# A change to a kernel

A Trainium2 kernel in Tile. Each change is traced through the code before it is run; then its result is given, and at the end why.

## The inputs

From the reference program:

~~~python
kernel_name = 'mk_recurrent_d1_jaxref_r2_1e5ea2'
~~~

The reference program's inputs, by name, type and shape:

~~~text
L0_attn_x: float32 [16, 1024, 512]
L0_attn_W_el: float32 [512, 24]
L0_attn_b_el: float32 [24]
L0_attn_W_le: float32 [24, 512]
L0_attn_b_le: float32 [512]
L0_ffn_router_w: float32 [8, 512]
L0_ffn_expert_weights: float32 [8, 512, 512]
~~~

## The kernel

This version passes the check below. Parts that the changes do not touch are left out, as marked.

~~~python
import math
from contextlib import ExitStack
import concourse.bass as bass
import concourse.tile as tile
from concourse import mybir
from concourse._compat import with_exitstack
F32 = mybir.dt.float32
BF16 = mybir.dt.bfloat16
U32 = mybir.dt.uint32
U16 = mybir.dt.uint16
I32 = mybir.dt.int32
AF = mybir.ActivationFunctionType
ALU = mybir.AluOpType
AX = mybir.AxisListType
ET = mybir.EngineType
P = 128
PSUM = bass.MemoryType.PSUM
DRAM = bass.MemoryType.DRAM
NPAIR = 28
W0, W1, BIAS, MEAN, SCALE, TOKEN, BITS, META = range(8)
ENTRY = META
# ... lines 22 to 26 left out
def kernel_body(
# ... lines 28 to 38 left out
    out: bass.AP,
):
    nc = tc.nc
    E = x.shape[-1]
    H = E // 2
    NE = expert_w.shape[0]
    L = w_lat.shape[2] - NE
    KC = E // P
    TPT = 4
    BLK = TPT * P
    xf = x.rearrange("b s e -> (b s) e")
    of = out.rearrange("b s e -> (b s) e")
    N = xf.shape[0]
    NT = N // P
    NB = N // BLK
# ... lines 54 to 62 stand in the diff
    SOON = 80
    PARTS_OF = (30, NPURE - 30)
    assert PARTS_OF[0] <= SOON - NREST
    const = ctx.enter_context(tc.tile_pool(name="const", bufs=1))
    bt = ctx.enter_context(tc.tile_pool(name="bt", bufs=1))
    dram = ctx.enter_context(tc.tile_pool(name="dram", bufs=1, space=DRAM))
    lists = dram.tile([NPAIR * N, ENTRY], I32, name="lists")
    yd = dram.tile([N, E], F32, name="yd")
    ed = dram.tile([NITEM * P, E], F32, name="ed")
    ident = const.tile([P, P], F32, name="ident")
    ident_b = const.tile([P, P], BF16, name="ident_b")
    wle3 = const.tile([96, E], BF16, name="wle3")
    w_sb = const.tile([P, NE, KC, E], F32, name="w_sb")
    small = ctx.enter_context(tc.tile_pool(name="small", bufs=3))
    mid = ctx.enter_context(tc.tile_pool(name="mid", bufs=1))
    p1c = ctx.enter_context(tc.tile_pool(name="p1c", bufs=1))
    ps_g = ctx.enter_context(tc.tile_pool(name="ps_g", bufs=2, space=PSUM))
    own = ctx.enter_context(tc.tile_pool(name="own", bufs=1))
    p1 = ExitStack()
    xin = p1.enter_context(tc.tile_pool(name="xin", bufs=5))
# ... lines 83 to 91 stand in the diff
    ones_b = p1c.tile([P, P], BF16, name="ones_b")
    ones_f = p1c.tile([1, P], F32, name="ones_f")
    iota_e = p1c.tile([P, NE], F32, name="iota_e")
    cum = p1c.tile([P, NPAIR], BF16, name="cum")
    tok = p1c.tile([P, NT], I32, name="tok")
    eps = p1c.tile([P, 1], F32, name="eps")
# ... lines 98 to 108 left out
    steplo_r = row_sb[:, NPAIR : 2 * NPAIR]
    stephi_r = row_sb[:, 2 * NPAIR : 3 * NPAIR]
    bel_r = row_sb[:, 3 * NPAIR : 3 * NPAIR + L]
# ... lines 112 to 125 stand in the diff
    ht = sp.tile([TPT * L, TPT * 12], F32, name="ht")
    scales = (2, 4, 8, 16, 32)
    lx = [math.log(sc) for sc in scales]
    NS, HW = len(scales), 2 * E // P
# ... lines 130 to 138 stand in the diff
        nc.scalar.dma_start(
            out=row_sb,
            in_=rows.rearrange("(o n) -> o n", o=1).to_broadcast([P, rows.shape[0]]),
        )
        xts[2] = load_block(2)
# ... lines 144 to 156 stand in the diff
        g.memset(st.own, 0.0)
        for h in range(0, P, P // 2):
            g.memset(st.own[h : h + P // 2, h : h + P // 2], 1.0 / E)
        kf = sp.tile([P, KC + HW], F32, name="kf")
        v.tensor_copy(kf, ki)
        st.wide = sp.tile([P, NS - 1, HW], F32, name="wide")
        st.part = sp.tile([P, NS - 1, HW], F32, name="part")
        for i, sc in enumerate(scales[:-1]):
            n = float(sc * sc)
            v.tensor_scalar(st.wide[:, i, :], kf[:, KC:], n, None, ALU.is_lt)
            v.tensor_scalar(st.part[:, i, :], st.wide[:, i, :], 1.0 / n, None, ALU.mult)
        n = float(NS)
        den = n * sum(x_ * x_ for x_ in lx) - sum(lx) ** 2
        st.slope = sp.tile([P, NS], F32, name="slope")
        for i, x_ in enumerate(lx):
            v.memset(st.slope[:, i : i + 1], -(n * x_ - sum(lx)) / den)
        v.memset(eps, EPS)
        st.kf = kf[:, 0:KC]
    def arguments():
# ... lines 176 to 181 left out
        st.by1 = sp.tile([P, 2, KC], F32, name="by1")
        st.by0 = sp.tile([P, 2, KC], F32, name="by0")
        v.tensor_scalar(st.by1[:, 0, :], ka, 0.5, 1.0, ALU.mult, ALU.add)
        v.tensor_mul(st.by1[:, 1, :], ka, ka)
        v.tensor_scalar(st.by1[:, 1, :], st.by1[:, 1, :], 0.1, 1.0, ALU.mult, ALU.add)
        v.tensor_scalar(st.by0[:, 0, :], ka, -math.pi, None, ALU.add)
        v.tensor_scalar(st.by0[:, 1, :], ka, -1.0, -0.5 * math.pi, ALU.mult, ALU.add)
    def more_constants():
        v, g = nc.vector, nc.gpsimd
        g.iota(tok, pattern=[[BLK, NB], [1, TPT]], base=0, channel_multiplier=TPT)
        g.iota(ti, pattern=[[0, 1]], base=0, channel_multiplier=1)
        g.iota(qi, pattern=[[P, NITEM]], base=0, channel_multiplier=1)
        g.memset(ioff, 0)
        g.memset(ones_b, 1.0)
        g.memset(cum, 0.0)
# ... lines 197 to 202 stand in the diff
        sums = sp.tile([P, NS], F32, name="sums")
        every = head.unsqueeze(1)
        v.tensor_mul(cut, st.part, every.to_broadcast([P, NS - 1, HW]))
        v.tensor_reduce(sums[:, 0 : NS - 1], cut, AX.X, ALU.add)
        v.tensor_reduce(sums[:, NS - 1 :], head, AX.X, ALU.add)
        pm, pn = pys[0][:, 0, 0:NS], pys[1][:, 0, 0:NS]
        nc.tensor.matmul(
            pm[:, 0 : NS - 1], st.all, sums[:, 0 : NS - 1], start=True, stop=True
        )
        nc.tensor.matmul(pm[:, NS - 1 :], st.own, sums[:, NS - 1 :], start=True, stop=True)
        arguments()
        above = sp.tile([P, NS, HW], F32, name="above")
        v.tensor_tensor(
            above, every.to_broadcast([P, NS, HW]),
            pm.unsqueeze(2).to_broadcast([P, NS, HW]), ALU.is_gt,
        )
        v.tensor_mul(above[:, 0 : NS - 1, :], above[:, 0 : NS - 1, :], st.wide)
        cnt = sp.tile([P, NS], F32, name="cnt")
        v.tensor_reduce(cnt, above, AX.X, ALU.add)
# ... lines 222 to 229 stand in the diff
        v.scalar_tensor_tensor(ly, ly, 1.0, st.slope, ALU.mult, ALU.mult, accum_out=dim)
        v.tensor_scalar(dim, dim, 1.0, 2.0, ALU.max, ALU.min)
        d2 = sp.tile([P, 1], F32, name="d2")
        v.tensor_scalar(d2, dim, 0.2, None, ALU.mult)
        arg = sp.tile([P, 2, KC], F32, name="arg")
        v.tensor_scalar(arg, st.by1, d2, dim, ALU.add, ALU.mult)
        v.tensor_add(arg, arg, st.by0)
# ... lines 237 to 314 stand in the diff
            lambda: v.tensor_copy(ht_b, ht),
            lambda: v.tensor_copy(bit_i, bit_r),
            lambda: v.tensor_copy(ident_b, ident),
            lambda: v.tensor_copy(tri_b, tri),
            lambda: v.tensor_copy(base_b, base_r[0:1, :]),
            lambda: v.tensor_copy(tf, ti),
# ... lines 321 to 330 stand in the diff
        for k in (1, 2):
            ops += [
                lambda: v.tensor_sub(wh, wh, term),
                lambda: v.tensor_copy(term, wh),
                lambda k=k: kept(k),
            ]
# ... lines 337 to 344 stand in the diff
    ps_t = p1.enter_context(tc.tile_pool(name="ps_t", bufs=2, space=PSUM))
    ps_y = p1.enter_context(tc.tile_pool(name="ps_y", bufs=2, space=PSUM))
    pys = [ps_y.tile([P, 2, 512], F32, name=f"py{i}", bufs=1) for i in range(2)]
    recs = [p1c.tile([P, 2 * GT, META], F32, name=f"rec{i}") for i in range(4)]
# ... lines 349 to 353 left out
    class Group:
        pass
    groups = [Group() for _ in range(NG)]
# ... lines 357 to 471 stand in the diff
            k.bits = small.tile([P, GT, L], BF16, name="bits", bufs=2)
            nc.vector.tensor_tensor(
                k.bits, k.ex[:, :, 0:L], negb.unsqueeze(1).to_broadcast([P, GT, L]), ALU.is_gt
            )
        def turn_bits(h):
            if h == 0:
                k.bt = small.tile([TPT * L, GT // TPT, P], BF16, name="bt", bufs=2)
            pg = ps_g.tile([P, 512], F32, name="pg")[0 : TPT * L, 0:P]
            nc.tensor.matmul(
                pg, k.bits[:, h : h + TPT, :].rearrange("p j l -> p (j l)"), ident_b, start=True, stop=True
            )
            nc.scalar.copy(k.bt[:, h // TPT, :], pg)
        def syndrome():
            pg = ps_g.tile([P, 512], F32, name="pg")[:, 0 : GT * 12]
            k.pg = pg.rearrange("p (j n) -> p j n", n=12)
# ... lines 487 to 518 left out
    def route(n: int):
        t0, S = rounds[n]
        SN = [P, S, NE]
        st = Group()
        def new(name, shape, dt=F32):
            full = [P, {S: 2 * GT}.get(shape[1], shape[1])] + list(shape[2:])
            made = small.tile(full, dt, name=name, bufs=4 if name == "dst" else 1)
            return made[:, 0 : shape[1]]
        def wide(a):
# ... lines 528 to 530 left out
        def begin():
            s, j = t0 // GT, t0 % GT
            st.ex = groups[s].wide[:, j : j + S]
            st.rec = recs[(t0 // (2 * GT)) % 4][:, t0 % (2 * GT) : t0 % (2 * GT) + S, :]
            st.mx = st.m1 = new("mx", [P, S])
            v.tensor_reduce(st.mx, st.ex[:, :, L:X], AX.X, ALU.max)
            v.tensor_copy(st.rec.bitcast(I32)[:, :, TOKEN], tok[:, t0 : t0 + S])
# ... lines 538 to 541 left out
        def total():
            st.sm = new("sm", [P, S])
            st.den = new("den", [P, S])
            st.ch = small.tile([P, 2, S], F32, name="ch", bufs=1)
            st.wt = small.tile([P, 2, S], F32, name="wt2", bufs=1)
            v.tensor_reduce(st.sm, st.pb, AX.X, ALU.add)
# ... lines 548 to 597 left out
        A = S // 4
        def quads():
            st.q4 = small.tile([P, 4, NPAIR], BF16, name="q4", bufs=1)[:, 0:A]
            o4 = st.oh.rearrange("p (a b) k -> p a b k", b=4)
            two = small.tile([P, 4, 2, NPAIR], BF16, name="q2", bufs=1)[:, 0:A]
# ... lines 603 to 605 left out
            pr = ps_g.tile([P, 512], F32, name="pg")[:, 0 : S * NPAIR]
# ... lines 607 to 638 left out
        def where():
            st.dst = new("dst", [P, S], I32)
            with nc.allow_low_precision("whole numbers"):
                v.tensor_reduce(st.dst, st.pl, AX.X, ALU.add)
# ... lines 643 to 661 left out
        def swap():
            st.lo = new("lo", [P, S])
            v.tensor_tensor(st.lo, st.athot1, st.athot2, ALU.is_gt)
            v.tensor_sub(st.den, st.wt[:, 0, :], st.wt[:, 1, :])
        weights = [
            weigh,
            biases,
            lambda: v.tensor_add(st.rec[:, :, BIAS], st.ch[:, 0, :], st.ch[:, 1, :]),
            swap,
            lambda: v.tensor_mul(st.lo, st.lo, st.den),
            lambda: v.tensor_add(st.rec[:, :, W0], st.wt[:, 1, :], st.lo),
            lambda: v.tensor_sub(st.rec[:, :, W1], st.wt[:, 0, :], st.lo),
        ]
        ranks = [None, place, where]
        ranks += [lambda: scatters.extend(lambda j=j: scatter(j) for j in range(S))]
# ... lines 677 to 686 stand in the diff
    stats = [bt.tile([P, TOKEN, n], F32, name=f"stats{i}") for i, n in enumerate(PARTS_OF)]
    woff = [bt.tile([1, 2 * P], I32, name=f"woff{i}") for i in range(2)]
    qc = bt.tile([P, NITEM], F32, name="qc")
# ... lines 690 to 695 left out
    def floors(to, src, shift):
        nc.vector.tensor_scalar(to, src, shift, 1.0 / P, ALU.add, ALU.mult)
        nc.vector.tensor_scalar(to, to, MAGIC, -MAGIC, ALU.add, ALU.add)
    def whole_ops(part: int):
        k = Group()
        n = PARTS_OF[part]
# ... lines 702 to 705 left out
            k.pc = ps_g.tile([P, 512], F32, name="pg")[0:NPAIR, 0:P]
# ... lines 707 to 713 left out
            k.po = ps_g.tile([P, 512], F32, name="pg")[:, 0 : 2 * NPAIR]
# ... lines 715 to 718 left out
        def where():
            start = mid.tile([P, 2 * NPAIR], F32, name="starts")
            nc.vector.tensor_copy(start, k.po)
            scr = mid.tile([P, NPAIR], F32, name="scr")
            k.at = mid.tile([P, 3], F32, name="at3")
            for i, st_ in enumerate((start[:, NPAIR:], steplo_r, stephi_r)):
                nc.vector.scalar_tensor_tensor(
                    scr, start[:, 0:NPAIR], tf, st_, ALU.is_le, ALU.mult,
                    accum_out=k.at[:, i : i + 1],
                )
            k.idx = mid.tile([P, 1], I32, name="idx")
            nc.vector.tensor_add(k.idx, k.at[:, 0:1], tf)
        def experts():
            k.pi = ps_g.tile([P, 512], F32, name="pg")[0:1, 0 : 2 * P]
# ... lines 733 to 750 left out
        def apart():
            k.tf = mid.tile([P, ENTRY, P], F32, name="ttf")
            nc.vector.tensor_copy(
                k.tf[0:n, 0:TOKEN, :],
                k.tt.bitcast(F32)[0:n, :, 0:TOKEN].rearrange("t c o -> t o c"),
            )
            nc.vector.tensor_copy(
                k.tf[0:n, TOKEN:, :], k.tt[0:n, :, TOKEN:].rearrange("t c o -> t o c")
            )
        def turned():
            k.pt = ps_g.tile([P, 512], F32, name="pg")[:, 0 : ENTRY * n].rearrange(
                "p (o t) -> p o t", o=ENTRY
            )
            for o in range(ENTRY):
                nc.tensor.transpose(k.pt[:, o, :], k.tf[0:n, o, :], ident[0:n, 0:n])
        def kept():
# ... lines 767 to 775 stand in the diff
            nc.tensor.matmul(k.ph, upto_o, md.full, start=True, stop=True)
        def bounded():
            if part == 0:
                md.h = mid.tile([NPAIR, P], F32, name="h")
                nc.vector.tensor_scalar(md.h, k.ph, float(n), None, ALU.min)
            else:
                more = mid.tile([NPAIR, P], F32, name="more")
                nc.vector.tensor_sub(more, k.ph, md.h)
                nc.vector.scalar_tensor_tensor(
                    md.h, more, float(n), md.h, ALU.min, ALU.add
                )
        aside.extend([None, lengths, None, full, None, rows_, None, where, upto, None, bounded])
        aside.extend([experts, None, fetch, None, None, apart, None, turned, None, kept])
    ready = set()
    def rest_b():
        pl = md.pl = ps_g.tile([P, 512], F32, name="pg")[0:NE, 0:P]
# ... lines 792 to 797 left out
        pr = md.pr = ps_g.tile([P, 512], F32, name="pg")[:, 0:NR]
# ... lines 799 to 810 left out
    def item_ends(room):
        starts = first_i.rearrange("p (e k) -> p e k", e=NE)[:, :, 0]
        end = mid.tile([P, NE], F32, name="end")
# ... lines 814 to 851 left out
    def rest_adr(i: int, room, first, past):
# ... lines 853 to 856 left out
        nc.vector.tensor_tensor(
            cmp,
            q.unsqueeze(2).to_broadcast([P, n, NPAIR]),
            first_r.unsqueeze(1).to_broadcast([P, n, NPAIR]),
# ... lines 861 to 863 left out
        nc.vector.tensor_mul(cmp, cmp, step.unsqueeze(1).to_broadcast([P, n, NPAIR]))
        nc.vector.tensor_reduce(jump, cmp, AX.X, ALU.add)
        nc.vector.tensor_add(adr_r[:, i, first:past], jump, q)
        ready.add(("rest", i, first > 0))
    routes, now, aside, thrown = [], [], [], [0]
    lead = Group()
    def lead_x():
        assert ("whole", 0) in ready
# ... lines 872 to 878 stand in the diff
    def lead_turn():
        pt = ps_t.tile([P, KC, P], F32, name="pt")
        for c in range(KC):
            nc.tensor.transpose(pt[:, c, :], lead.xn[:, c * P : (c + 1) * P], ident)
        lead.xt = own.tile([P, KC, P], F32, name="xt0")
        nc.scalar.copy(lead.xt, pt)
    def gather(dst, src, idx, limit):
        nc.gpsimd.indirect_dma_start(
            out=dst,
            out_offset=None,
            in_=src,
            in_offset=bass.IndirectOffsetOnAxis(ap=idx, axis=0),
# ... lines 891 to 893 left out
    def push(queue, n=99):
        for _ in range(n):
# ... lines 896 to 899 left out
            queue.pop(0)
        if queue and queue[0] is None:
            queue.pop(0)
    def throw(n):
        for _ in range(min(n, len(scatters))):
            scatters.pop(0)()
            thrown[0] += 1
    def pass_1():
        scales = []
        def steps(ops, n):
            for _ in range(min(n, len(ops))):
                ops.pop(0)()
        nc.scalar.preload_act_table_set("natural_log_exp_and_others")
        loads()
        constants()
# ... lines 915 to 956 stand in the diff
            push(aside)
            if g == NT - 12:
# ... lines 959 to 966 stand in the diff
    AHEAD_K, AHEAD_X, AHEAD_P, AHEAD_Y, AHEAD_N, AHEAD_T = 11, 8, 4, 5, 6, 3
    BEHIND = 3
    xgp = ctx.enter_context(tc.tile_pool(name="xgp", bufs=14))
    w1 = ctx.enter_context(tc.tile_pool(name="w1", bufs=4))
    w2 = ctx.enter_context(tc.tile_pool(name="w2", bufs=3))
    ps_x = ctx.enter_context(tc.tile_pool(name="ps_x", bufs=1, space=PSUM))
    ps_e = ctx.enter_context(tc.tile_pool(name="ps_e", bufs=4, space=PSUM))
    ps_c = ctx.enter_context(tc.tile_pool(name="ps_c", bufs=1, space=PSUM))
    room = w2.tile([P, 512], F32, name="part0", bufs=2)
    pcs = ps_c.tile([96, 4, P], F32, name="pc")
    class Tile:
        def __init__(self, kind: str, n: int):
            self.kind, self.n = kind, n
    def fetch_tok(k):
        if k.kind == "whole":
            part = int(k.n >= PARTS_OF[0])
            assert ("whole", part) in ready
            t = k.n - part * PARTS_OF[0]
            k.tok = toks[part][:, t : t + 1]
            k.bits = masks[part][:, t : t + 1]
            k.w0, k.w1, k.bias, k.mean, k.scale = (
                stats[part][:, i, t : t + 1] for i in range(TOKEN)
            )
            return
        if k.kind == "item":
            entry = w2.tile([P, ENTRY], I32, name="entry", bufs=16)
            assert ("item", k.n // GI * GI) in ready
            adr = adr_i[:, k.n : k.n + 1]
        else:
            assert ("rest", 0, k.n >= half) in ready
            entry = w2.tile([P, ENTRY], I32, name="rentry", bufs=NREST)
# ... lines 998 to 1004 stand in the diff
        if k is tiles[0]:
            k.x = lead.x
            return
        k.x = xgp.tile([P, E], F32, name="xg")
        gather(k.x, xf, k.tok, N)
    def fetch_y(k):
        if k.kind == "item":
            return
        k.row = w2.tile([P, E], F32, name="yg", bufs=8)
        gather(k.row, yd, k.tok, N)
    def fetch_parts(k):
        if k.kind == "rest":
            k.parts = []
            for h in range(2):
                assert "stored" in ready and ("rest", 1 + h, k.n >= half) in ready
                part = w2.tile([P, E], F32, name=f"part{h}", bufs=2)
                gather(part, ed, adr_r[:, 1 + h, k.n : k.n + 1], NITEM * P)
                k.parts.append(part)
    def normalize(k):
# ... lines 1024 to 1032 stand in the diff
            k.xt = lead.xt
        if k.kind == "rest" or k is tiles[0]:
            return
        pt = ps_x.tile([P, KC * P], F32, name="pt2")
        for c in range(KC):
            nc.tensor.transpose(pt[:, c * P : (c + 1) * P], k.xn[:, c * P : (c + 1) * P], ident)
        k.xt = w1.tile([P, KC, P], F32, name="xt2", bufs=4)
        nc.scalar.copy(k.xt.rearrange("p c t -> p (c t)"), pt)
    def halves(k):
        k.pl = w1.tile([P, 2 * E], U16, name="pl", bufs=2)
        nc.scalar.copy(
            k.pl.rearrange("p (h e) -> p h e", h=2),
            k.xn.bitcast(U16).rearrange("p (e h) -> p h e", h=2),
        )
        k.plt = w1.tile([P, 2 * KC, P], U16, name="plt", bufs=3)
        nc.sync.dma_start_transpose(out=k.plt, in_=k.pl)
    def joined(k):
        k.xt = w1.tile([P, KC, P], F32, name="xt2", bufs=4)
# ... lines 1051 to 1055 left out
    def load_regs(src, i: int):
# ... lines 1057 to 1063 left out
        for n in range(4):
            regs[id(src), i + n] = vals[n]
    def expert(k, h: int):
        if k.kind == "whole":
            part = int(k.n >= PARTS_OF[0])
            src, i = woff[part], h * P + k.n - part * PARTS_OF[0]
        else:
            assert "experts" in ready
            src, i = ioff, k.n
        if (id(src), i) not in regs:
            load_regs(src, i)
        return regs.pop((id(src), i))
# ... lines 1076 to 1089 stand in the diff
            return
        k.b3 = w2.tile([P, 3, 32], BF16, name="b3", bufs=3)
        some = w2.tile([P, 32], I32, name="some", bufs=2)
        nc.vector.tensor_tensor(some, k.bits.to_broadcast([P, 32]), bit_i, ALU.bitwise_and)
        nc.vector.tensor_tensor(
            k.b3,
            some.unsqueeze(1).to_broadcast([P, 3, 32]),
            bit_i.unsqueeze(1).to_broadcast([P, 3, 32]),
            ALU.is_equal,
        )
    def turn_code(k):
        if k.kind == "item":
# ... lines 1102 to 1106 left out
        k.ct = w2.tile([96, P], BF16, name="ct", bufs=4)
        nc.scalar.copy(k.ct, pc)
    def mend(k):
        if k.kind == "item":
            return
        pool, name = (ps_e, "pe") if routes or aside else (ps_g, "pg")
        pw = k.pw = pool.tile([P, E], F32, name=name)
        nc.tensor.matmul(pw, k.ct, wle3, start=True, stop=True)
# ... lines 1115 to 1128 stand in the diff
        return (slice(0, H), slice(H, E)) if k is tiles[-1] else (slice(0, E),)
    def added(k, src):
        for c in parts_of(k):
            nc.vector.scalar_tensor_tensor(
                k.acc[:, c], src[:, c], k.w1, k.acc[:, c], ALU.mult, ALU.add
            )
            nc.scalar.activation(k.acc[:, c], k.acc[:, c], AF.Silu, bias=k.bias)
    def work_on(k, beside):
        if k.kind == "item":
            pe = product(k, 0)
            beside()
            res = w2.tile([P, E], F32, name=f"part{k.n % 2}", bufs=2)
# ... lines 1141 to 1186 left out
    for kind in kinds:
# ... lines 1188 to 1231 left out
    with tc.manual_schedule():
        gone = 0
        for n in range(-AHEAD_K, NTILE + 2):
# ... lines 1235 to 1261 left out
            if n >= 0:
                throw(3)
                if now:
                    now.pop(0)()
# ... lines 1266 to 1275 left out
):
    import numpy as np
    import concourse.bacc as bacc
    from concourse.bass_utils import run_bass_kernel_spmd
# ... lines 1280 to 1289 stand in the diff
    ).split()
    golay_t = np.zeros((24, 12), np.float32)
    golay_t[:12] = [[float(v) for v in r] for r in words]
    golay_t[12:] = np.eye(12)
    golay_4 = np.zeros((96, 48), np.float32)
    for j in range(4):
# ... lines 1296 to 1302 stand in the diff
    pairs = pairs_of(NE)
    dims = 2 * NPAIR + NE + 1
    unit = np.eye(dims)
    n_, h_, c_, one = unit[:NPAIR], unit[NPAIR : 2 * NPAIR], unit[2 * NPAIR : -1], unit[-1]
    whole = [h_[k] - (h_[k - 1] if k else 0.0) for k in range(NPAIR)]
    left = [n_[k] - P * whole[k] for k in range(NPAIR)]
    row_at = [k * float(N) * one + P * whole[k] for k in range(NPAIR)]
    first = [sum(left[:k], 0.0 * one) for k in range(NPAIR)]
# ... lines 1311 to 1313 left out
    starts = [
        P * sum(c_[:e], 0.0 * one) + sum([left[k] for k in segs[e][:i]], 0.0 * one)
# ... lines 1316 to 1345 left out
    base = np.arange(NPAIR) * float(N)
# ... lines 1347 to 1369 left out
        nc.dram_tensor(n, a.shape, mybir.dt.from_np(a.dtype), kind="ExternalInput").ap()
# ... lines 1371 to 1377 left out
~~~

## The check

Each version is built for the chip and then run in the instruction-level simulator with its race detector on. The run must end, and the outputs must be finite and agree with the reference within bounds. A version can fail by a data race, a semaphore race, a deadlock, NaN or inf, wrong values, a read of memory that it has not written, or a refusal by the build. The simulator fills memory that was never written with NaN and refuses most reads of bytes that still belong to an earlier tile. Tile gives a tile its slot at its first write; tiles of one tag take their slots in the order in which the code first writes them, while other ready work may be reordered; a deadlock over slots is found when the kernel is built.

## Change 1, to the kernel above

~~~diff
--- before.py
+++ after.py
@@ -54,9 +54,8 @@
     EPS = 1e-5
     X = L + NE
     Q = E // 4
-    XQ = X + Q
-    WY = 2 * XQ
-    C = X
+    XM = X + 1
+    PW = Q + XM
     NREST = NPAIR - 1
     NPURE = NT - NREST
     NITEM = 2 * NREST + NE - 1
@@ -83,9 +82,7 @@
     front = p1.enter_context(tc.tile_pool(name="front", bufs=2))
     work = p1.enter_context(tc.tile_pool(name="work", bufs=2))
     sp = p1.enter_context(tc.tile_pool(name="sp", bufs=1))
-    cs = sp.tile([P, X + Q], F32, name="cs")
-    cd = sp.tile([P, X + Q], F32, name="cd")
-    cm = sp.tile([P, 2, H + X], F32, name="cm")
+    fw = sp.tile([P, KC, PW], F32, name="fw")
     negb = p1c.tile([P, L], F32, name="negb")
     tri = p1c.tile([P, P], F32, name="tri")
     tri_b = p1c.tile([P, P], BF16, name="tri_b")
@@ -112,14 +109,15 @@
     bit_r = row_sb[:, 3 * NPAIR + L : 3 * NPAIR + L + 32]
     bit_i = p1c.tile([P, 32], I32, name="bit_i")
     ht_b = p1c.tile([TPT * L, TPT * 12], BF16, name="ht_b")
-    def load_block(b: int):
+    def load_block(b: int, parts: int = 1):
         xt = xin.tile([P, TPT, E], F32, name="xt")
-        nc.sync.dma_start(
-            out=xt, in_=xf[b * BLK : (b + 1) * BLK, :].rearrange("(p j) e -> p j e", p=P)
-        )
+        src = xf[b * BLK : (b + 1) * BLK, :].rearrange("(p j) e -> p j e", p=P)
+        n = TPT // parts
+        for j in range(0, TPT, n):
+            nc.sync.dma_start(out=xt[:, j : j + n, :], in_=src[:, j : j + n, :])
         return xt
-    bas = w_sb[:, NE - 2, 0:2, :].rearrange("p a (b n) -> p (a b) n", b=2)
-    gbas = w_sb[:, NE - 2, 2:4, :].rearrange("p a (b n) -> p (a b) n", b=2)
+    bas = w_sb[:, NE - 2, 0, :].rearrange("p (i n) -> p i n", i=KC)
+    gbas = w_sb[:, NE - 2, 1, :].rearrange("p (i n) -> p i n", i=KC)
     wl = w_sb[0:96, NE - 3, 2, :]
     wh = w_sb[0:96, NE - 3, 3, :]
     lat = sp.tile([P, KC, X], F32, name="lat")
@@ -130,9 +128,9 @@
     head = sp.tile([P, HW], F32, name="head")
     def loads():
         nc.sync.dma_start(out=head, in_=xf[0:2, :].rearrange("t (a j) -> (t a) j", j=HW))
-        nc.sync.dma_start(out=bas, in_=basis.rearrange("(c p) n -> p c n", p=P))
+        nc.sync.dma_start(out=bas, in_=basis)
         for b in range(2):
-            xts[b] = load_block(b)
+            xts[b] = load_block(b, 2 - b)
         nc.scalar.dma_start(out=lat, in_=w_lat)
         nc.scalar.dma_start(out=ident, in_=square[:, 0, :])
         nc.scalar.dma_start(out=ht, in_=golay_t)
@@ -144,13 +142,14 @@
         nc.sync.dma_start(out=tri, in_=square[:, 1, :])
         nc.sync.dma_start(out=wl, in_=w_le3)
         nc.sync.dma_start(out=ord_sb, in_=orders)
-        xts[3] = load_block(3)
+        for b in range(3, 5):
+            xts[b] = load_block(b)
     def constants():
         v, g = nc.vector, nc.gpsimd
         ki = sp.tile([P, KC + HW], I32, name="ki")
         g.iota(ki[:, KC:], pattern=[[1, HW]], base=0, channel_multiplier=HW)
-        g.iota(ki[:, 0:2], pattern=[[2, 2]], base=0, channel_multiplier=4)
-        g.iota(ki[:, 2:4], pattern=[[2 * P, 2]], base=1, channel_multiplier=2)
+        g.iota(ki[:, 0:3], pattern=[[1, 3]], base=0, channel_multiplier=2)
+        g.iota(ki[:, 3:4], pattern=[[0, 1]], base=1, channel_multiplier=2)
         st.all = sp.tile([P, P], F32, name="all")
         st.own = sp.tile([P, P], F32, name="own")
         g.memset(st.all, 1.0)
@@ -197,6 +196,11 @@
         g.memset(ones_f, 1.0)
         for e in range(NE):
             g.memset(iota_e[:, e : e + 1], float(e))
+        g.memset(fw[:, 0, PW - 1 :], 1.0 / E)
+        g.memset(fw[:, 1:KC, PW - 1 :], 0.0)
+    def mirrored(to, src, sub: bool):
+        op = nc.vector.tensor_sub if sub else nc.vector.tensor_add
+        op(to, src[..., 0, :], src[..., 1, ::-1])
     def setup():
         v = nc.vector
         cut = sp.tile([P, NS - 1, HW], F32, name="cut")
@@ -222,8 +226,6 @@
         nc.tensor.matmul(pn, st.all, cnt, start=True, stop=True)
         ly = sp.tile([P, NS], F32, name="ly")
         v.tensor_scalar(ly, pn, 1.0, None, ALU.max)
-        for py in pys:
-            v.memset(py[:, 1, X + H : WY], 0.0)
         nc.scalar.activation(ly, ly, AF.Ln)
         nc.scalar.preload_act_table(AF.Sin)
         dim = sp.tile([P, 1], F32, name="dim")
@@ -237,78 +239,46 @@
         sn = sp.tile([P, 2, KC], F32, name="sn")
         nc.scalar.activation(sn, arg, AF.Sin)
         nc.scalar.preload_act_table_set("natural_log_exp_and_others")
-        wp = sp.tile([P, 2, X], F32, name="wp")
+        two = sp.tile([P, 2, 2, X], F32, name="two")
         wt = sp.tile([P, KC, X], F32, name="wt")
-        v.tensor_add(wp, lat[:, 0:2, :], lat[:, 2:4, :])
-        v.tensor_sub(wt[:, 2:4, :], lat[:, 0:2, :], lat[:, 2:4, :])
-        total(0)
+        v.tensor_add(two[:, 0], lat[:, 0:2, :], lat[:, 2:4, :])
+        v.tensor_sub(two[:, 1], lat[:, 0:2, :], lat[:, 2:4, :])
+        v.tensor_add(wt[:, 0:2, :], two[:, :, 0, :], two[:, :, 1, :])
+        v.tensor_sub(wt[:, 2:4, :], two[:, :, 0, :], two[:, :, 1, :])
+        for i in range(2):
+            fold(0, i, slice(0, 2))
         gain = sp.tile([P, KC], F32, name="gain")
         v.tensor_mul(gain, sn[:, 0, :], sn[:, 1, :])
-        for c in range(KC):
-            n_ = Q if c < 2 else H
-            v.tensor_scalar(
-                gbas[:, c, 0:n_], bas[:, c, 0:n_], gain[:, c : c + 1], None, ALU.mult
-            )
-        for h in range(2):
-            nc.tensor.matmul(
-                pys[0][:, h, 0:Q], bas[:, h, 0:Q], gbas[:, h, 0:Q], start=True, stop=True
-            )
-        for i in range(2):
-            for c in range(2):
-                nc.tensor.matmul(
-                    pys[1][:, i, 0:H], bas[:, 2 + c, i * P : (i + 1) * P], gbas[:, 2 + c, :],
-                    start=(c == 0), stop=(c == 1),
-                )
-        for g in range(1, 4):
-            total(g)
-        v.tensor_add(wt[:, 0, :], wp[:, 0, :], wp[:, 1, :])
-        v.tensor_sub(wt[:, 1, :], wp[:, 0, :], wp[:, 1, :])
-        spread(0)
-        level()
-        fold(0)
-        spread(1)
-        nc.scalar.copy(cs[:, X:], pys[0][:, 0, 0:Q])
-        nc.scalar.copy(cd[:, X:], pys[0][:, 1, 0:Q])
-        v.tensor_scalar(cs[:, L:X], wt[:, 0, L:], 0.25, None, ALU.mult)
-        v.tensor_scalar(cd[:, L:X], wt[:, 1, L:], 0.25, None, ALU.mult)
-        v.tensor_scalar(cm[:, :, H + L :], wt[:, 2:4, L:], 0.5, None, ALU.mult)
-        spread(2)
-        nc.scalar.copy(cm[:, :, 0:H], pys[1][:, :, 0:H])
+        v.tensor_mul(gbas, bas, gain.unsqueeze(2).to_broadcast([P, KC, Q]))
+        pf = pys[0][:, 1, :].rearrange("p (i n) -> p i n", i=KC)
+        for i in range(KC):
+            nc.tensor.matmul(pf[:, i, :], bas[:, i, :], gbas[:, i, :], start=True, stop=True)
+        pw = ps_g.tile([P, 512], F32, name="pg")
+        middle = pw[:, KC * L : KC * L + NE]
+        pw = pw[:, 0 : KC * L].rearrange("p (c n) -> p c n", n=L)
+        nc.tensor.matmul(middle, st.all, wt[:, 0, L:], start=True, stop=True)
+        for i in range(2, 4):
+            fold(0, i, slice(0, 2))
+        nc.scalar.copy(fw[:, 0:2, 0:Q], pf[:, 0:2, :])
+        v.tensor_copy(fw[:, 2:4, 0:Q], pf[:, 2:4, :])
         transpose(0)
-        pw = ps_g.tile([P, 512], F32, name="pg")[:, 0 : KC * L].rearrange(
-            "p (c n) -> p c n", n=L
-        )
-        nc.tensor.matmul(pw[:, 0, :], cs[:, X:], wt[:, 0, 0:L], start=True, stop=True)
-        nc.tensor.matmul(pw[:, 1, :], cd[:, X:], wt[:, 1, 0:L], start=True, stop=True)
-        for i in range(2):
-            for c in range(2):
-                nc.tensor.matmul(
-                    pw[:, 2 + i, :], cm[:, c, i * P : (i + 1) * P], wt[:, 2 + c, 0:L],
-                    start=(c == 0), stop=(c == 1),
-                )
-        spread(3)
-        fold(1)
-        begin, middle, end = scale(0, slice(0, TPT))
-        begin()
-        nc.scalar.copy(cs[:, 0:L], pw[:, 0, :])
-        nc.scalar.copy(cd[:, 0:L], pw[:, 1, :])
-        nc.scalar.copy(cm[:, :, H : H + L], pw[:, 2:4, :])
-        middle()
-        transpose(1)
-        end()
-        total(4)
-        spread(4)
-        total(5)
-        spread(5)
+        v.scalar_tensor_tensor(wt[:, 0, L:], middle, -1.0 / P, wt[:, 0, L:], ALU.mult, ALU.add)
+        for i in range(KC):
+            nc.tensor.matmul(pw[:, i, :], fw[:, i, 0:Q], wt[:, i, 0:L], start=True, stop=True)
+        v.tensor_scalar(fw[:, :, Q + L : Q + X], wt[:, :, L:], 0.25, None, ALU.mult)
+        v.tensor_copy(fw[:, :, Q : Q + L], pw)
+        for i in range(4):
+            fold(0, i, slice(2, 4))
+    def apart(a, *n):
+        if len(n) == 1:
+            return a.rearrange("p (a n) -> p a n", a=n[0])
+        return a.rearrange("p (a h n) -> p a h n", a=n[0], h=n[1])
     def setup_code():
         v = nc.vector
         term = sp.tile([96, E], BF16, name="term")
         def kept(k):
             r = slice(32 * k, 32 * k + 32)
-            v.tensor_copy(
-                by_turns(wle3[r, 0:H]), term[r, 0:H].rearrange("p (a q c) -> p a q c", a=2, c=C)
-            )
-            v.tensor_copy(wle3[r, H:E], term[r, H:E])
+            v.tensor_copy(wle3[r, :], term[r, :])
         ops = [
             lambda: v.tensor_scalar(rev, iota_e, -1.0, float(NE), ALU.mult, ALU.add),
             lambda: v.tensor_scalar(negb, bel_r, -1.0, None, ALU.mult),
@@ -321,10 +291,9 @@
             lambda: v.tensor_copy(qf, qi),
             lambda: v.tensor_add(wh[:, 0:H], wl[:, 0:H], wl[:, H:E]),
             lambda: v.tensor_sub(wh[:, H:E], wl[:, 0:H], wl[:, H:E]),
-            lambda: v.tensor_scalar(wh, wh, 0.5, None, ALU.mult),
-            lambda: v.tensor_add(wl[:, 0:Q], wh[:, 0:Q], wh[:, Q:H]),
-            lambda: v.tensor_sub(wl[:, Q:H], wh[:, 0:Q], wh[:, Q:H]),
-            lambda: v.tensor_scalar(wh[:, 0:H], wl[:, 0:H], 0.5, None, ALU.mult),
+            lambda: mirrored(apart(wl[:, 0:H], 2), apart(wh, 2, 2), False),
+            lambda: mirrored(apart(wl[:, H:E], 2), apart(wh, 2, 2), True),
+            lambda: v.tensor_scalar(wh, wl, 0.25, None, ALU.mult),
             lambda: v.tensor_copy(term, wh),
             lambda: kept(0),
         ]
@@ -337,8 +306,7 @@
         return ops
     GT = 2 * TPT
     NG = NT // GT
-    AHEAD_S, AHEAD_L = 11, 17
-    PBUFS = AHEAD_S + 1
+    AHEAD_S, AHEAD_L = 6, 21
     RT = 2 * GT
     rounds = [(t, RT) for t in range(0, NT, RT)]
     xts = {}
@@ -357,115 +325,116 @@
     for s in range(NG):
         groups[s].rec = recs[(s // 2) % 4][:, (s % 2) * GT : (s % 2 + 1) * GT, :]
     st = Group()
-    ps, pms, pmts, ybs = {}, {}, {}, {}
-    def total(g: int):
+    ts, hs, pmts, ybs = {}, {}, {}, {}
+    folds = []
+    def fold(b: int, i: int, js=slice(0, TPT)):
+        k, a = groups[b * TPT // GT], b * TPT % GT
+        x = xts[b][:, js, :]
+        if b not in ts:
+            ts[b] = front.tile([P, TPT, E], F32, name="halved", bufs=1)
+            hs[b] = front.tile([P, TPT, E], F32, name="folded", bufs=2)
+        t, h = ts[b][:, js, :], hs[b][:, js, :]
+        if i == 0:
+            if a == 0 and js.start == 0:
+                k.first = small.tile([P, GT], F32, name="first", bufs=4)
+                k.sq2 = small.tile([P, GT], F32, name="sq2", bufs=4)
+            nc.vector.tensor_add(t[:, :, 0:H], x[:, :, 0:H], x[:, :, H:E])
+            nc.vector.tensor_copy(k.first[:, a + js.start : a + js.stop], x[:, :, 0])
+        elif i == 1:
+            nc.vector.tensor_sub(t[:, :, H:E], x[:, :, 0:H], x[:, :, H:E])
+        else:
+            to = h[:, :, 0:H] if i == 2 else h[:, :, H:E]
+            mirrored(
+                to.rearrange("p j (a n) -> p j a n", a=2),
+                t.rearrange("p j (a h n) -> p j a h n", a=2, h=2),
+                i == 3,
+            )
+    def spread(g: int):
+        k, j = groups[g // GT], g % GT
+        x = xts[g // TPT][:, g % TPT, :]
+        if j == GT - 1:
+            k.bn = small.tile([P, 6], F32, name="bn", bufs=2)
+            nc.vector.bn_stats(k.bn, x)
+            return
+        no = work.tile([P, E], BF16, name="no", bufs=1)
+        nc.scalar.activation(
+            no, x, AF.Square, bias=x[:, 0:1], scale=-1.0, accum_out=k.sq2[:, j : j + 1],
+        )
+    def blocks(py):
+        return py[:, :, 0 : 2 * PW].rearrange("p h (a c) -> p h a c", a=2)
+    def take(g: int):
         k, j = groups[g // GT], g % GT
         if j == 0:
-            k.sum = small.tile([P, GT], F32, name="sum")
-            k.sq2 = small.tile([P, GT], F32, name="sq2")
-        xr = xts[g // TPT][:, g % TPT, :]
-        ps[g] = front.tile([P, H], F32, name="pp", bufs=PBUFS)
-        nc.vector.scalar_tensor_tensor(
-            ps[g], xr[:, 0:H], 1.0, xr[:, H:E], ALU.mult, ALU.add,
-            accum_out=k.sum[:, j : j + 1],
-        )
-        if g % TPT == TPT - 1:
-            a = j - TPT + 1
-            means.append((k, slice(a, j + 1)))
-    means = []
-    def level():
-        while means:
-            k, js = means.pop()
-            nc.scalar.activation(k.rec[:, js, MEAN], k.sum[:, js], AF.Copy, scale=-4.0 / E)
-    def spread(g: int):
-        k, j = groups[g // GT], g % GT
-        no = work.tile([P, E], BF16, name="no", bufs=2)
-        nc.scalar.activation(
-            no, xts[g // TPT][:, g % TPT, :], AF.Square, bias=k.sum[:, j : j + 1],
-            scale=-float(E), accum_out=k.sq2[:, j : j + 1],
-        )
-    def scale(s: int, js=slice(0, 8)):
+            k.raw = small.tile([P, GT, XM], F32, name="raw", bufs=2)
+        py = pys[g % 2]
+        nc.vector.tensor_reduce(
+            k.raw[:, j, :], blocks(py)[:, :, :, Q:PW].rearrange("p h a c -> p c h a"),
+            AX.XY, ALU.add,
+        )
+    def scale(s: int):
         k = groups[s]
-        r = k.rec[:, js, SCALE]
-        per = 1.0 / E**3
+        r, mean = k.rec[:, :, SCALE], k.raw[:, :, X]
         o = Group()
+        v = nc.vector
         def made(name):
-            return small.tile([P, GT], F32, name=name, bufs=2)[:, js]
+            return small.tile([P, GT], F32, name=name, bufs=2)
+        def off():
+            o.d, o.dev = made("ln_d"), made("dev")
+            v.tensor_copy(k.rec[:, :, MEAN], mean)
+            v.tensor_sub(o.d, mean, k.first)
+            v.tensor_mul(o.d, o.d, o.d)
+            v.scalar_tensor_tensor(o.dev, o.d, -float(E), k.sq2, ALU.mult, ALU.add)
+            o.ag = small.tile([P, 2], F32, name="ag", bufs=2)
+            v.bn_aggr(o.ag, k.bn)
+            v.tensor_scalar(o.dev[:, GT - 1 :], o.ag[:, 1:2], float(E), None, ALU.mult)
+            v.tensor_scalar(o.dev, o.dev, 1.0 / E, 0.0, ALU.mult, ALU.max)
         def a():
             o.ln = made("ln")
-            nc.scalar.activation(o.ln, k.sq2[:, js], AF.Ln, bias=eps, scale=per)
+            nc.scalar.activation(o.ln, o.dev, AF.Ln, bias=eps)
             o.v = made("ln_v")
-            nc.vector.tensor_scalar(o.v, k.sq2[:, js], -0.5 * per, -0.5 * EPS, ALU.mult, ALU.add)
+            v.tensor_scalar(o.v, o.dev, -0.5, -0.5 * EPS, ALU.mult, ALU.add)
         def b():
             nc.scalar.activation(o.ln, o.ln, AF.Exp, scale=-0.5)
             o.sq = made("ln_sq")
             nc.scalar.activation(o.sq, o.ln, AF.Square)
         def c():
-            nc.vector.tensor_mul(o.v, o.sq, o.v)
-            nc.vector.scalar_tensor_tensor(r, o.v, 1.5, o.ln, ALU.add, ALU.mult)
-        return [a, b, c]
-    def fold(g: int):
-        k, j = groups[g // GT], g % GT
-        xr = xts[g // TPT][:, g % TPT, :]
-        p = ps.pop(g)
-        sd = front.tile([P, H], F32, name="sd")
-        nc.vector.scalar_tensor_tensor(
-            sd[:, 0:Q], p[:, 0:Q], k.rec[:, j, MEAN : MEAN + 1], p[:, Q:H], ALU.add, ALU.add
-        )
-        nc.vector.tensor_sub(sd[:, Q:H], p[:, 0:Q], p[:, Q:H])
-        m = front.tile([P, H], F32, name="mm")
-        nc.vector.tensor_sub(m, xr[:, 0:H], xr[:, H:E])
-        pms[g] = sd, m
+            v.tensor_mul(o.v, o.sq, o.v)
+            v.scalar_tensor_tensor(r, o.v, 1.5, o.ln, ALU.add, ALU.mult)
+            if s % 2 == 0:
+                k.wide = small.tile([P, 2 * GT, X], F32, name="ex", bufs=2)
+                k.ex = k.wide[:, 0:GT]
+            else:
+                k.ex = groups[s - 1].wide[:, GT:]
+            v.tensor_mul(k.ex, k.raw[:, :, 0:X], r.unsqueeze(2).to_broadcast([P, GT, X]))
+        return [off, a, b, c]
     def transpose(g: int):
-        pm = pms.pop(g)
+        h = hs[g // TPT][:, g % TPT, :]
         pt = ps_t.tile([P, KC, P], F32, name="pt")
         for c in range(KC):
-            nc.tensor.transpose(pt[:, c, :], pm[c // 2][:, c % 2 * P : (c % 2 + 1) * P], ident)
+            nc.tensor.transpose(pt[:, c, :], h[:, c * P : (c + 1) * P], ident)
         pmts[g] = front.tile([P, KC, P], F32, name="pmt", bufs=2)
         nc.scalar.copy(pmts[g], pt)
-    def by_turns(a):
-        return a.rearrange("p (q a c) -> p a q c", a=2, c=C)
-    def y_room(g: int):
-        b = g // TPT
-        if g % TPT == 0:
-            ybs[b] = work.tile([P, TPT, 2, WY], F32, name="yb", bufs=2)
-        return ybs[b][:, g % TPT, :]
     def filt(g: int):
-        k, j = groups[g // GT], g % GT
+        b, j = g // TPT, g % TPT
         pmt = pmts.pop(g)
         py = pys[g % 2]
-        both = by_turns(py[:, 0, 0:WY])
-        for a, w in enumerate((cs, cd)):
+        for i in range(KC):
             nc.tensor.matmul(
-                both[:, a], pmt[:, a, :], w.rearrange("p (q c) -> p q c", c=C),
-                start=(a == 0), stop=(a == 1),
-            )
-        for c in range(2):
-            nc.tensor.matmul(
-                py[:, 1, 0 : X + H], pmt[:, 2 + c, :], cm[:, c, :], start=(c == 0), stop=(c == 1)
-            )
-        nc.scalar.activation(
-            y_room(g), py[:, :, 0:WY], AF.Copy, scale=k.rec[:, j, SCALE : SCALE + 1]
-        )
-        if g % TPT == TPT - 1:
-            store(g // TPT)
+                blocks(py)[:, i // 2, i % 2, :], pmt[:, i, :], fw[:, i, :],
+                start=True, stop=True,
+            )
+        if j == 0:
+            ybs[b] = work.tile([P, TPT, E], F32, name="yb", bufs=2)
+        nc.scalar.copy(
+            ybs[b][:, j, :].rearrange("p (h a n) -> p h a n", h=2, a=2),
+            blocks(py)[:, :, :, 0:Q],
+        )
+        if j == TPT - 1:
+            store(b)
     def store(b: int):
         nc.sync.dma_start(
-            out=yd[b * BLK : (b + 1) * BLK, :].rearrange("(p j) n -> p j n", p=P),
-            in_=ybs[b].rearrange("p j h n -> p j (h n)")[:, :, 2 * X : 2 * X + E],
-        )
-    def take_ex(b: int, first: int = 0, past: int = TPT):
-        s, a = b * TPT // GT, b * TPT % GT
-        k = groups[s]
-        if s % 2:
-            k.ex = groups[s - 1].wide[:, GT:]
-        elif a + first == 0:
-            k.wide = small.tile([P, 2 * GT, X], F32, name="ex", bufs=2)
-            k.ex = k.wide[:, 0:GT]
-        to = k.ex[:, a + first : a + past]
-        y = ybs[b][:, first:past]
-        nc.vector.tensor_add(to, y[:, :, 0, 0:X], y[:, :, 0, X : 2 * X])
-        nc.vector.tensor_add(to, to, y[:, :, 1, H : H + X])
+            out=yd[b * BLK : (b + 1) * BLK, :].rearrange("(p j) n -> p j n", p=P), in_=ybs[b]
+        )
     def code(s: int):
         k = groups[s]
         def bits():
@@ -677,10 +646,8 @@
         ranks += [more, lambda: v.tensor_add(cum, cum, st.mo)]
         ops += [quads, None, rank] + chances + weights
         return ops + ranks
-    def load_expert(e: int):
-        nc.sync.dma_start(
-            out=w_sb[:, e, :, :], in_=expert_w[e].rearrange("(c p) o -> p c o", p=P)
-        )
+    def load_expert(e: int, c: int):
+        nc.sync.dma_start(out=w_sb[:, e, c, :], in_=expert_w[e][c * P : (c + 1) * P, :])
     qf = bt.tile([P, NITEM], F32, name="qf")
     toks = [bt.tile([P, n], I32, name=f"toks{i}") for i, n in enumerate(PARTS_OF)]
     masks = [bt.tile([P, n], I32, name=f"masks{i}") for i, n in enumerate(PARTS_OF)]
@@ -767,9 +734,6 @@
             nc.vector.tensor_copy(toks[part], k.pt[:, TOKEN, :])
             nc.vector.tensor_copy(masks[part], k.pt[:, BITS, :])
             nc.vector.tensor_copy(stats[part], k.pt[:, 0:TOKEN, :])
-            nc.vector.tensor_scalar(
-                stats[part][:, MEAN, :], stats[part][:, MEAN, :], -0.25, None, ALU.mult
-            )
             ready.add(("whole", part))
         def upto():
             k.ph = ps_g.tile([P, 512], F32, name="pg")[0:NPAIR, 0:P]
@@ -872,7 +836,8 @@
         lead.x = own.tile([P, E], F32, name="x0")
         gather(lead.x, xf, toks[0][:, 0:1], N)
     def lead_normal():
-        lead.xn = work.tile([P, E], F32, name="xn0", bufs=1)
+        assert not folds
+        lead.xn = front.tile([P, TPT, E], F32, name="halved", bufs=1)[:, 0, :]
         nc.vector.tensor_scalar(
             lead.xn, lead.x, stats[0][:, MEAN, 0:1], stats[0][:, SCALE, 0:1], ALU.subtract, ALU.mult
         )
@@ -915,42 +880,39 @@
         more_constants()
         setup()
         rest = setup_code()
-        totals, spreads = list(range(6, NT)), list(range(6, NT))
-        for g in range(-2, NT):
-            if (g + AHEAD_L) % TPT == 0 and 4 <= (g + AHEAD_L) // TPT < NB:
+        spreads = list(range(NT))
+        folds.extend((b, i) for b in range(1, NB) for i in range(4))
+        loaded = 0
+        for g in range(-1, NT):
+            if (g + AHEAD_L) % TPT == 0 and 5 <= (g + AHEAD_L) // TPT < NB:
                 xts[(g + AHEAD_L) // TPT] = load_block((g + AHEAD_L) // TPT)
-            if g >= 4 and g % TPT == 2 and g // TPT <= NE:
-                load_expert(g // TPT - 1)
-            if g % TPT == 1 and g > 1:
-                take_ex(g // TPT - 1)
+            if loaded < NE * KC and loaded * (NT - 12) <= (g - 5) * NE * KC:
+                load_expert(*divmod(loaded, KC))
+                loaded += 1
             if g < 0:
                 continue
-            if g + 2 < NT:
-                fold(g + 2)
-            level()
+            if g > 0:
+                take(g - 1)
+                if g % GT == 0:
+                    scales += scale(g // GT - 1) + [lambda s=g // GT - 1: now.extend(code(s))]
+            while folds and 4 * folds[0][0] + folds[0][1] <= min(2 * g + 5, g + 6):
+                fold(*folds.pop(0))
             steps(scales, 1)
-            while totals and totals[0] <= g + AHEAD_S + 1 and totals[0] <= 2 * g + GT:
-                total(totals.pop(0))
-            while spreads and spreads[0] <= g + AHEAD_S and spreads[0] <= 2 * g + GT - 1:
-                spread(spreads[0])
-                s, j = divmod(spreads.pop(0), GT)
-                if j == GT - 1:
-                    scales += scale(s, slice(TPT, GT)) if s == 0 else scale(s)
-            if 1 < g + 1 < NT:
+            while spreads and spreads[0] <= min(g + AHEAD_S, 2 * g + 1):
+                spread(spreads.pop(0))
+            if g + 1 < NT:
                 transpose(g + 1)
             steps(rest, 2)
             if g == NT - 1:
                 lead_turn()
             filt(g)
-            if g % GT == 1 and g > 1:
-                now.extend(code(g // GT - 1))
             for n, (t, size) in enumerate(rounds):
-                if g == t + size + 1:
+                if g == t + size + 6:
                     routes.extend(route(n))
                     if t + size == SOON:
                         routes.append(lambda: whole_ops(0))
             if g < NT - TPT:
-                throw(1)
+                throw(1 + (g > SOON))
             if now:
                 now.pop(0)()
             push(routes, 4)
@@ -959,8 +921,10 @@
                 lead_x()
             if g == NT - 4:
                 lead_normal()
-        assert not scales
-        take_ex(NB - 1)
+        assert loaded == NE * KC
+        take(NT - 1)
+        for op in scales + scale(NG - 1):
+            op()
     with tc.manual_schedule():
         pass_1()
     p1.close()
@@ -998,7 +962,7 @@
             adr = adr_r[:, 0, k.n : k.n + 1]
         gather(entry, lists, adr, NPAIR * N)
         k.tok, k.bits = (entry[:, i : i + 1] for i in (TOKEN, BITS))
-        k.w0, k.w1, k.bias, k.low, k.scale = (
+        k.w0, k.w1, k.bias, k.mean, k.scale = (
             entry.bitcast(F32)[:, i : i + 1] for i in range(TOKEN)
         )
     def fetch_x(k):
@@ -1024,9 +988,6 @@
         if k.kind == "rest" or k is tiles[0]:
             return
         k.xn = w1.tile([P, E], F32, name="xn2", bufs=4)
-        if k.kind == "item":
-            k.mean = w2.tile([P, 1], F32, name="mean1", bufs=2)
-            nc.vector.tensor_scalar(k.mean, k.low, -0.25, None, ALU.mult)
         nc.vector.tensor_scalar(k.xn, k.x, k.mean, k.scale, ALU.subtract, ALU.mult)
     def turn(k):
         if k is tiles[0]:
@@ -1076,14 +1037,15 @@
     def product(k, h: int):
         pe = ps_e.tile([P, E], F32, name="pe")
         e = expert(k, h)
-        for c in range(KC):
-            nc.tensor.matmul(
-                pe.unsqueeze(1),
-                k.xt[:, c, :],
-                w_sb[:, bass.ds(e, 1), c, :],
-                start=(c == 0),
-                stop=(c == KC - 1),
-            )
+        for o in parts_of(k) if h else (slice(0, E),):
+            for c in range(KC):
+                nc.tensor.matmul(
+                    pe[:, o].unsqueeze(1),
+                    k.xt[:, c, :],
+                    w_sb[:, bass.ds(e, 1), c, o],
+                    start=(c == 0),
+                    stop=(c == KC - 1),
+                )
         return pe
     def triple(k):
         if k.kind == "item":
@@ -1115,14 +1077,14 @@
     def spread_out(k):
         if k.kind == "item":
             return
-        nc.vector.tensor_add(k.row, k.pw, k.row)
-        k.mix = w2.tile([P, E], F32, name="mix", bufs=3)
-        sd, m = by_turns(k.row[:, 0:H]), k.row[:, H:E]
-        mix = k.mix[:, 0:H].rearrange("p (a q c) -> p a q c", a=2, c=C)
-        nc.vector.tensor_add(mix[:, 0], sd[:, 0], sd[:, 1])
-        nc.vector.tensor_sub(mix[:, 1], sd[:, 0], sd[:, 1])
-        nc.vector.tensor_sub(k.mix[:, H:E], k.mix[:, 0:H], m)
-        nc.vector.tensor_add(k.mix[:, 0:H], k.mix[:, 0:H], m)
+        nc.vector.scalar_tensor_tensor(k.row, k.row, k.scale, k.pw, ALU.mult, ALU.add)
+        mix = w2.tile([P, E], F32, name="mix", bufs=1)
+        to, pos, neg = apart(mix, 2, 2), apart(k.row[:, 0:H], 2), apart(k.row[:, H:E], 2)
+        nc.vector.tensor_add(to[:, :, 0, :], pos, neg)
+        nc.vector.tensor_sub(to[:, :, 1, ::-1], pos, neg)
+        k.mix = k.row
+        nc.vector.tensor_add(k.mix[:, 0:H], mix[:, 0:H], mix[:, H:E])
+        nc.vector.tensor_sub(k.mix[:, H:E], mix[:, 0:H], mix[:, H:E])
     def scaled(out, src, k):
         nc.scalar.activation(out, src, AF.Copy, scale=k.w0)
     def parts_of(k):
@@ -1280,10 +1242,16 @@
     E = L0_attn_x.shape[-1]
     N = L0_attn_x.shape[0] * L0_attn_x.shape[1]
     NE = L0_ffn_expert_weights.shape[0]
-    k = np.arange(E)
-    turn = 2.0 * np.pi * ((k[:, None] * k[None, :]) % E) / E
-    basis = ((np.cos(turn) + np.sin(turn)) / np.sqrt(E)).astype(np.float32)
-    basis = np.concatenate([basis[k::n, : E // 2] for k, n in ((0, 4), (2, 4), (1, 2))])
+    p, n = np.arange(P), np.arange(P) + 0.5
+    tables = ((np.cos, 2 * p), (np.sin, 2 * p + 1), (np.sin, 2 * p + 2), (np.cos, 2 * p + 1))
+    basis = np.stack(
+        [
+            np.sqrt(np.where(k == 0, 0.0, np.where(k == E // 2, 1.0, 2.0)) / E)[:, None]
+            * f(2.0 * np.pi * k[:, None] * n[None, :] / E)
+            for f, k in tables
+        ],
+        axis=1,
+    ).astype(np.float32)
     words = (
         "111011100011 110111000110 101110001101 011100011011 000011111111 111100000000 "
         "000011110000 110011001100 101010101010 010101010101 100110011001 011001100110"
@@ -1296,7 +1264,8 @@
         golay_4[24 * j : 24 * j + 24, 12 * j : 12 * j + 12] = golay_t
     square = np.stack([np.eye(P), np.triu(np.ones((P, P)), 1)], axis=1).astype(np.float32)
     w_lat = np.concatenate([np.asarray(L0_attn_W_el), np.asarray(L0_ffn_router_w).T], axis=1)
-    w_lat = w_lat.reshape(E // P, P, -1).transpose(1, 0, 2)
+    w_lat = w_lat.reshape(E // P, P, -1).transpose(1, 0, 2).copy()
+    w_lat[:, 1::2] = w_lat[::-1, 1::2].copy()
     w_le3 = np.zeros((3, 32, E), np.float32)
     w_le3[:, :24] = np.asarray(L0_attn_W_le)
     w_le3[:, 24] = np.asarray(L0_attn_b_le)
~~~

### Trace

1. Hunks in order.
 - Names XM and PW replace XQ, WY and C.
 - `fw` replaces `cs`, `cd` and `cm`.
 - `load_block` gains `parts`; `bas` and `gbas` shrink to one chunk of `w_sb` each.
 - Blocks 3 and 4 are preloaded; the `ki` iotas change.
 - Two memsets of `fw`'s last column and `mirrored` are added.
 - The memset of `pys` goes; setup of `wt`, `pf`, `middle`, `pw` and `fw` is rewritten.
 - `wle3` folds by mirror; AHEAD_S = 6, AHEAD_L = 21.
 - `fold`, `spread`, `take`, `scale`, `transpose`, `filt` and `store` are new, with tags "halved" (1), "folded" (2), "first" and "sq2" (4), "bn", "raw" and "yb".
 - Experts load by chunk; MEAN loses its -0.25 factor; `lead.xn` moves into tag "halved".
 - The pass_1 loop is rescheduled.
 - Pass 2: `k.mean`, split `product`, `spread_out`.
 - Host: `basis` and `w_lat`.

2. Sizes. `golay_4` is 96 by 48 over four tokens, so L = 24. NPAIR = 28 gives NE = 8. W_le fits E = 4P = 512 (KC = 4, four tables of 128). So X = 32, XM = 33, Q = 128, PW = 161, H = 256, GT = 8.

3. Does the folding match the basis? `fold` gives x(n)+x(n+H) in half 0 and the difference in half 1. `mirrored` then adds or subtracts n against 255-n. Chunks in order are even-sum, odd-sum, even-difference, odd-difference. At half-sample positions, even cosine and odd sine are symmetric about H, even sine and odd cosine antisymmetric. The tables are cos 2p, sin 2p+1, sin 2p+2, cos 2p+1, which match. `ki` gives 2p, 2p+1, 2p+2 and 2p+1, which match too. k = 256 has weight 1/E, the right norm. k = 0 has weight 0, which is right for centred input and makes the uncentred x harmless.

4. Latent weights. The host reverses chunks 1 and 3, so `two` and `wt` produce the same four chunks. Router columns take 0.25, the inverse of folding twice. The centring subtracts sum/P before the factor 0.25, that is sum/512. Code columns are F_i times `wt` with no factor, right for an inner product with the unfolded output. The mean column is 1/E on chunk 0 only. `spread_out` inverts the folds: pos+neg, pos-neg reversed, then sum and difference. `wle3` carries 0.25 in the same layout. The arithmetic closes.

5. PSUM. `blocks(py)` puts columns 0 to 160 and 161 to 321 in each 2 KiB bank, inside 512 fp32. Each matmul is `start=True, stop=True`, a group of one. The Trainium skill's page on PSUM says a first matmul clears bits and not data, so the neighbour block stays. `pf` fills bank 1 of `pys[0]` exactly (4 × 128). `middle` is columns 96 to 103 of the "pg" tile and `pw` is 0 to 95, so they are disjoint. ScalarE and VectorE both copy from `pf`; these are same-bank accesses of one tensor, which Tile serializes.

6. Fold schedule. The bound is min(2g+5, g+6). At g=0: (1,0) and (1,1). At g=1: (1,2) and (1,3). `transpose(4)` is at g=3, after all of block 1. In the middle, `transpose(4b)` is at g=4b-1 with bound 4b+5 ≥ 4b+3. "folded" of block b is first written at g=4b-4, while block b-2 was last transposed at g=4b-6. The last fold has index 4(NB-1)+3 = NT-1, done by g=NT-7, so `assert not folds` at NT-4 holds, and "halved" is free for `lead.xn`.

7. Can the loads deadlock over "xt" (5 slots)? `loads()` fills blocks 0 to 4. At g=-1, (−1+21)/4 = 5, so block 5 is written before `spread(0..3)`, which come at g=0 and g=1 (bound 2g+1). At g=3 block 6 precedes `spread(6)` and `spread(7)`. Afterwards block b loads at g=4b-21 and `spread(4b-17)` came at 4b-23, which is earlier. For the two early cases the sync queue waits on ScalarE and VectorE. Do those need a later sync DMA? Spreads 0 to 3 need only block 0, and `filt(0)` needs no store. `store(0)` follows `spread(7)` in the code and nothing before g=3 needs it. `tri` and `wl` stand earlier in the queue. No cycle appears if the engines advance on their own; a strictly serial slot assignment is the remaining risk.

8. Expert chunks. With loaded=0 the first comes at g=5, at most one per step. Destination and source rows match the old `(c p) o` layout. Overwriting `bas`, `gbas`, `wl` and `wh` comes tens of steps after setup, and Tile tracks those tiles. Closed.

9. `spread`, first group. For j = 0 to 6 it runs `accum_out=k.sq2[:, j : j + 1]`. For j = 7 it runs
 `k.bn = ...; nc.vector.bn_stats(k.bn, x); return`.
 So `k.sq2[:, 7:8]` is not written there. Does another line write it? `fold` makes it with `k.sq2 = small.tile([P, GT], F32, name="sq2", bufs=4)` and writes only `k.first`. `take` and `filt` do not touch it.

10. Who reads column 7? `off()` in `scale(s)`:
 `v.scalar_tensor_tensor(o.dev, o.d, -float(E), k.sq2, ALU.mult, ALU.add)`.
 The operand is the whole tile, columns 0 to 7. Then
 `v.tensor_scalar(o.dev[:, GT - 1 :], o.ag[:, 1:2], float(E), ...)`
 replaces the result in column 7. So the value does not reach `Ln` or an output, yet the bytes are read. The first such read is `scale(0)`, appended at g=8. Slot rotation cannot supply the column either: in all of "sq2"'s slots column 7 is left unwritten by every group. The first read meets bytes never written (NaN filled), or bytes of another tile if the space had an earlier owner.

11. Could the neighbours share this fault? `k.first` has 4+4 columns from two blocks (block 0 in two slices 0:2, 2:4): complete. `k.raw` gets columns 0 to 7 from `take`, the last of group s at g=8(s+1), just before `scale(s)` is queued: complete. `k.bn` has 6 values written by `bn_stats`, with two slots enough. `fw` is written as 0:128 from `pf`, 128:152 from `pw`, 152:160 from `wt`, and 160 by memsets: complete.

12. Space. `front` goes from 12·1024+2·1024+2·1024+4096 = 20480 to 8192+16384+4096 = 28672 bytes. `work` falls by 1024 ("no"), 4096 ("yb") and 2048 ("xn0"). `sp` falls by 1008 and gains 256. "raw" adds 2112. The growth is about 2.5 KiB; the total cannot be formed.

13. Pass 2. `product` with column halves writes disjoint parts of one bank, each group finished before the next starts. `k.mean` now names the entry's MEAN, stored as the plain mean by `off()`. `mix` with one slot is read before the next tile's write. Closed.

14. Weighing. The whole-tile read of `k.sq2` happens on every schedule in every group, with column 7 written by nobody. It should be met at the first `scale(0)`. The overwrite afterwards keeps NaN out of the outputs, so the expected form is a refused read of unwritten memory rather than bad values. The early "xt" loads of step 7 are only a possible earlier failure at build, and NaN in `o.dev` is another face of the same fault.

Verdict before the run: it reads memory that it has not written, or goes out of bounds (chance of passing: 8 in 100).

### Result

The version read memory that it had not written, or went out of bounds.

~~~text
RuntimeError: Attempt to read data for sbuf tensor sq2_263 (id: 80) accessed memory that's partially uninitialized
~~~

## Why change 1 failed

Another version passed the same check. Against the failing version:

~~~diff
--- before.py
+++ after.py
@@ -383,7 +383,10 @@
             v.tensor_copy(k.rec[:, :, MEAN], mean)
             v.tensor_sub(o.d, mean, k.first)
             v.tensor_mul(o.d, o.d, o.d)
-            v.scalar_tensor_tensor(o.dev, o.d, -float(E), k.sq2, ALU.mult, ALU.add)
+            v.scalar_tensor_tensor(
+                o.dev[:, 0 : GT - 1], o.d[:, 0 : GT - 1], -float(E), k.sq2[:, 0 : GT - 1],
+                ALU.mult, ALU.add,
+            )
             o.ag = small.tile([P, 2], F32, name="ag", bufs=2)
             v.bn_aggr(o.ag, k.bn)
             v.tensor_scalar(o.dev[:, GT - 1 :], o.ag[:, 1:2], float(E), None, ALU.mult)
~~~

The rule comes from the check's text and the message: a VectorE instruction's read of never-written bytes is refused, even if the result is discarded. `spread` writes `accum_out=k.sq2[:, j : j + 1]` only for `j` from 0 to 6. At `j == GT - 1`, which is 7, it runs `nc.vector.bn_stats(k.bn, x)` and returns. No other printed line writes `k.sq2`, so 7 of its 8 columns are filled.

At `g` = 8, `scale(0)` is queued and its `off()` reads the whole tile: `v.scalar_tensor_tensor(o.dev, o.d, -float(E), k.sq2, ...)`. That fits the message naming `sq2_263` as "partially uninitialized". The message does not name the instruction. This is the only printed reader of `k.sq2`, and the version that passes changes this instruction alone.

The repair restricts the output and both tensor inputs to columns `0 : GT - 1`. This removes the read itself, so it is a cure. Column 7 of `o.dev` still comes from `o.ag[:, 1:2]`, written before the clamp reads it.

On a chip (not run), the operation is elementwise and has no accumulator output. The stray value would reach only `o.dev[:, 7]`, which the next write replaces, so by the code only the checker objects.

In the kernel before the change, `spread` wrote every column of `k.sq2`.

The trace in hindsight. Steps 9 and 10 decided it: seven columns written, eight read. Step 14 rightly kept NaN out of the outputs.

Step 3 is false in "even cosine and odd sine are symmetric about H". Pairing n with 255-n at half-sample positions reflects about H/2 = 128; about H = 256 an odd sine is antisymmetric. The four-way split in that step still holds.

The space sum of step 12 recounts to 2384 bytes, near its "about 2.5 KiB", but formed no total. The passing version leaves those buffers and the "xt" loads as they are. Its pass settles the space, the possible deadlock left open in step 7, and the arithmetic of steps 3 and 4 within the check's bounds. Step 13 closed the one-slot `mix` by assertion.

To carry over. When a change sends one column of a statistics tile down another path, list which columns each branch writes and compare them with every whole-tile read. A later overwrite of the result does not excuse the read of the missing column.
